# A change to a kernel

A Trainium2 kernel in Tile. Each change is traced through the code before it is run; then its result is given, and at the end why.

## The inputs

From the reference program:

~~~python
kernel_name = 'mk_macaron_d1_jaxref_r8_19b785'
_drawn_inputs = setup_inputs
def setup_inputs(seed: int=0):
    np.random.seed(seed)
    _w = jnp.asarray
    def _L0_attn_setup():
        import jax, jax.numpy as jnp
        from jax import lax
        import numpy as np
        D_MODEL, D_INNER, D_STATE, D_CONV, DT_RANK = (128, 256, 16, 4, 64)
        B, L = (2, 128)
        key = jax.random.key(seed)
        ks = jax.random.split(key, 10)
        s = lambda *sh: 1.0 / np.sqrt(sh[0])
        return {'x': jax.random.normal(ks[0], (B, L, D_MODEL), jnp.float32), 'W_in': jax.random.normal(ks[1], (D_MODEL, 2 * D_INNER), jnp.float32) * s(D_MODEL), 'conv_w': jax.random.normal(ks[2], (D_INNER, D_CONV), jnp.float32) * s(D_CONV), 'conv_b': jax.random.normal(ks[3], (D_INNER,), jnp.float32) * 0.1, 'W_x': jax.random.normal(ks[4], (D_INNER, DT_RANK + 2 * D_STATE), jnp.float32) * s(D_INNER), 'W_dt': jax.random.normal(ks[5], (DT_RANK, D_INNER), jnp.float32) * s(DT_RANK), 'b_dt': jax.random.uniform(ks[6], (D_INNER,), jnp.float32, -4.0, -2.0), 'A_log': jnp.log(jnp.broadcast_to(jnp.arange(1, D_STATE + 1, dtype=jnp.float32), (D_INNER, D_STATE))), 'D_param': jnp.ones((D_INNER,), jnp.float32), 'W_out': jax.random.normal(ks[7], (D_INNER, D_MODEL), jnp.float32) * s(D_INNER)}
    _L0_attn_in = _L0_attn_setup()
    def _L0_ffn_setup():
        import jax, jax.numpy as jnp
        import numpy as np
        B, S, H = (2, 128, 128)
        E, F = (8, 512)
        GATE_TEMP = 0.1
        key = jax.random.key(seed)
        ks = jax.random.split(key, 6)
        s_h = 1.0 / np.sqrt(H)
        s_f = 1.0 / np.sqrt(F)
        return {'hidden_states': jax.random.normal(ks[0], (B, S, H), dtype=jnp.float32), 'w_router': jax.random.normal(ks[1], (H, E), dtype=jnp.float32) * s_h, 'w_gating': jax.random.normal(ks[2], (H, E), dtype=jnp.float32) * s_h, 'w_gate': jax.random.normal(ks[3], (E, H, F), dtype=jnp.float32) * s_h, 'w_up': jax.random.normal(ks[4], (E, H, F), dtype=jnp.float32) * s_h, 'w_down': jax.random.normal(ks[5], (E, F, H), dtype=jnp.float32) * s_f}
    _L0_ffn_in = _L0_ffn_setup()
    _d = {'L0_attn_x': _L0_attn_in['x'], 'L0_attn_W_in': _L0_attn_in['W_in'], 'L0_attn_conv_w': _L0_attn_in['conv_w'], 'L0_attn_conv_b': _L0_attn_in['conv_b'], 'L0_attn_W_x': _L0_attn_in['W_x'], 'L0_attn_W_dt': _L0_attn_in['W_dt'], 'L0_attn_b_dt': _L0_attn_in['b_dt'], 'L0_attn_A_log': _L0_attn_in['A_log'], 'L0_attn_D_param': _L0_attn_in['D_param'], 'L0_attn_W_out': _L0_attn_in['W_out'], 'L0_ffn_w_router': _L0_ffn_in['w_router'], 'L0_ffn_w_gating': _L0_ffn_in['w_gating'], 'L0_ffn_w_gate': _L0_ffn_in['w_gate'], 'L0_ffn_w_up': _L0_ffn_in['w_up'], 'L0_ffn_w_down': _L0_ffn_in['w_down']}
    _x0 = _d['L0_attn_x']
    _d['L0_attn_x'] = jax.random.normal(jax.random.fold_in(jax.random.key(seed), 1), (4, 1024, 128), dtype=_x0.dtype)
    del _x0
    return _d
def setup_inputs(seed=0):
    import zlib
    import numpy as np
    out = dict(_drawn_inputs(seed))
    spreads = {'L0_attn_D_param': (1.0, 0.2)}
    factors = {}
    for name, (base, spread) in spreads.items():
        noise = np.random.default_rng([zlib.crc32(name.encode()), seed]).standard_normal(out[name].shape)
        drawn = base * np.exp(spread * noise) if base else spread * noise
        out[name] = jnp.asarray(drawn.astype(out[name].dtype))
    for name, factor in factors.items():
        out[name] = (out[name] * factor).astype(out[name].dtype)
    return out
~~~

## The kernel

This version passes the check below. Parts that the changes do not touch are left out, as marked.

~~~python
from contextlib import ExitStack
import concourse.bass as bass
import concourse.tile as tile
from concourse import mybir
from concourse.masks import make_identity
from concourse._compat import with_exitstack
F32 = mybir.dt.float32
F32R = mybir.dt.float32r
AF = mybir.ActivationFunctionType
ALU = mybir.AluOpType
AX = mybir.AxisListType
ET = mybir.EngineType
PSUM = bass.MemoryType.PSUM
DRAM = bass.MemoryType.DRAM
HB = 3
BIG = 11
TMP = 3
TOL = 0.4
START = (72, 144, 232, 328, 432, 544, 656, 744)
REST = (4, 9, 17, 19, 23, 25, 29, 35, 37)
FRONT = {0: (5, 7, 8, 15, 16, 18, 21, 27, 29)}
ZT = {0: 11}
SOON = (0, 4, 6, 14, 15)
CALM = (4, 5)
SPR = 1.56
EPI = 130
LOOSE = (-58, -53, -37, -35, -28, -11, 4)
WHEN = {4: (-22, -19, -13, -11, -8, -3, 8), 6: (-45, -42, -29, -27, -20, -11, 6), 14: (-54, -49, -29, -27, -20, -11, 5), 15: (-42, -38, -30, -28, -22, -11, 4)}
WIDE = (0, 16, 32, 32, 32, 16, 8, 16)
EARLY = (-1, 1, 5, 5, 5, 4, 1, 5)
LATE = (-1, 15, 15, 15, 15, 15, 15, 15)
NA = 1
GT = 4
PO = 10
POW = 4
WL = -5
WS = 3
SPL = (*range(1, 9), *range(112, 127))
OWN = 9
CWT0 = 11
FENDS = {0: 8, 1: 9, 9: 9, 15: 8}
OUT = 3
SL = 0.3
LOCK = (1.21, 0.71, 1.18, 0.66)
CAP = 5.8
NEVER = 1e9
WAIT = 12
QUEUE = 9
class Plan:
    def __init__(self):
        self.pe = self.act = self.dve = self.pool = 0.0
        self.table = None
        self.hi, self.lo = [], []
        self.reader = None
        self.locks = []
        self.spare = []
        self.bank = 0.0
    def on_pe(self, cost, after=0.0):
        self.pe = max(self.pe, after) + cost
        return self.pe + 0.1
    def on_act(self, cost, after=0.0, table=None):
        self.act = max(self.act, after)
        if table and table != self.table:
            self.act += 1.29
            self.table = table
        self.act += cost
        return self.act + 0.1
    def on_pool(self, cost, after):
        self.pool = max(self.pool, after)
        self.locks.append((self.pool, self.pool + cost))
        self.pool += cost
        return self.pool + 0.1
    def unlocked(self, t):
        for a, b in self.locks[-12:]:
            if a <= t < b:
                return b
        return t
    def wait_bank(self, name):
        self.pe = max(self.pe, self.bank, self.reader[4] if self.reader else 0.0)
    def bank_free(self):
        r = self.reader
        if r and not r[3]:
            r_at = max(self.act if r in self.spare else self.dve, r[2]) + r[1] + 0.1
        else:
            r_at = r[4] if r else 0.0
        return max(self.bank, r_at)
    def act_put(self, fn, cost, ready, first=False):
        it = [fn, cost, ready, False, None, first]
        self.spare.insert(sum(o[5] for o in self.spare) if first else len(self.spare), it)
        return it
    def act_fill(self, limit):
        while True:
            fits = [o for o in self.spare if max(self.act, o[2]) + o[1] <= limit]
            if not fits:
                return
            self.act_run(min(fits, key=lambda o: max(self.act, o[2])))
    def act_run(self, it):
        self.spare.remove(it)
        it[3], it[4] = True, self.on_act(it[1], it[2])
        it[0]()
    def act_need(self, *its):
        for it in its:
            if not it[3]:
                self.act_run(it)
        return max(it[4] for it in its)
    def put(self, fn, cost, ready=0.0, low=False):
        it = [fn, cost, max(ready, 0.0), False]
        (self.lo if low else self.hi).append(it)
        return it
    def run(self, it):
        q = self.hi if it in self.hi else self.lo
        q.remove(it)
        it[3] = True
        self.dve = max(self.dve, it[2])
        if it[1] in LOCK:
            self.dve = self.unlocked(self.dve)
            self.pool = max(self.pool, self.dve + it[1])
        self.dve += it[1]
        it.append(self.dve + 0.1)
        it[0]()
    def due(self, it):
        t = max(it[2], self.dve)
        return self.unlocked(t) if it[1] in LOCK else t
    def pick(self):
        c = self.hi + self.lo[:1]
        return min(c, key=self.due) if c else None
    def fill(self, limit):
        while True:
            it = self.pick()
            if it is None or self.due(it) >= limit:
                return
            self.run(it)
    def need(self, done):
        while not done():
            assert self.hi or self.lo
            self.run(self.hi[0] if self.hi else self.lo[0])
    def need_lo(self, left):
        while len(self.lo) > left:
            self.run(self.lo[0])
    def now(self, fn, cost, ready, slack):
        self.fill(ready - slack)
        self.dve = max(self.dve, ready) + cost
        fn()
        return self.dve + 0.1
# ... lines 145 to 164 left out
):
    nc = tc.nc
    V, G, S, T = nc.vector, nc.gpsimd, nc.scalar, nc.tensor
    NB, L, H = x_in.shape
    E, _, F = w_gate.shape
    DI = conv_w.shape[0]
    NS = A_log.shape[1]
    R = W_dt.shape[0]
    TB = 512
    J = TB // 128
    NBLK = NB * L // TB
    BPB = L // TB
    FC = F // 128
    ND = DI // 128
    NE2 = 2 * E
    P = 128
    xf = x_in.rearrange("b l h -> (b l) h")
    of = out.rearrange("b l h -> (b l) h")
    const = ctx.enter_context(tc.tile_pool(name="const", bufs=1))
    sb = ctx.enter_context(tc.tile_pool(name="sb", bufs=1))
    ps = ctx.enter_context(tc.tile_pool(name="ps", bufs=1, space=PSUM))
    dr = ctx.enter_context(tc.tile_pool(name="dr", bufs=2, space=DRAM))
    plan = Plan()
    def big(name):
        return sb.tile([P, 2, TB], F32, tag="big", bufs=BIG, name=name)
    def misc(name):
        if plan.reader in plan.spare:
            plan.act_need(plan.reader)
        plan.need(lambda: plan.reader is None or plan.reader[3])
        plan.wait_bank(name)
        return ps.tile([P, TB], F32, tag="misc", bufs=1, name=name)
    assert NBLK == 8
    order = [(1, 0), (1, 1), (1, 2), (1, 3), (2, 0), (1, 4), (2, 1), (1, 5), (2, 2), (1, 6), (1, 7)]
    order += [(2, k) for k in range(3, NBLK)]
    xt, fed, mixed = {}, set(), set()
    def load_x(k):
        t = sb.tile([P, J, H], F32, tag="x", bufs=6, name=f"x_{k}")
        nc.sync.dma_start(
            out=t, in_=xf[k * TB : (k + 1) * TB, :].rearrange("(j p) h -> p j h", p=P)
        )
        xt[k] = t
    load_x(0)
    wrg = sb.tile([P, P], F32, tag="tmp", bufs=TMP, name="wrg")
    V.memset(wrg, 0.0)
    nc.sync.dma_start(out=wrg[:, 0:E], in_=w_router)
    nc.sync.dma_start(out=wrg[:, E:NE2], in_=w_gating)
    ident = const.tile([P, P], F32, name="ident")
    make_identity(nc, ident)
    nhalf = const.tile([P, J], F32, name="nhalf")
    V.memset(nhalf, -0.5)
    minus = const.tile([P, J], F32, name="minus")
    V.memset(minus, -1.0)
    over = const.tile([P, J], F32, name="over")
    eps9 = const.tile([P, J], F32, name="eps9")
    V.memset(over, -1.0 / H)
    V.memset(eps9, 1e-9)
    wrg_h = const.tile([P, P], F32R, name="wrg_h")
    wrg_l = const.tile([P, P], F32R, name="wrg_l")
    def split_router():
        V.tensor_copy(wrg_h, wrg)
        V.tensor_tensor(wrg_l, wrg, wrg_h.bitcast(F32), ALU.subtract)
    wh, wl, wd, raws = {}, {}, {}, {}
    def load_expert(e):
        tag, bufs = (("xc", 1), ("y", 2))[e % 3 > 0]
        raw = sb.tile([P, 2, F], F32, tag=tag, bufs=bufs, name=f"wraw_{e}")
        nc.sync.dma_start(out=raw[:, 0, :], in_=w_gate[e])
        nc.sync.dma_start(out=raw[:, 1, :], in_=w_up[e])
        wd[e] = const.tile([P, FC * H], F32, name=f"wd_{e}")
        nc.sync.dma_start(
            out=wd[e].rearrange("p (c h) -> p c h", c=FC),
            in_=w_down[e].rearrange("(c p) h -> p c h", p=P),
        )
        wh[e] = const.tile([P, 2, F], F32R, name=f"wh_{e}")
        wl[e] = const.tile([P, 2, F], F32R, name=f"wl_{e}")
        raws[e] = raw
    def split_expert(e):
        raw = raws.pop(e)
        if e == 0:
            V.tensor_copy(wh[e], raw)
            V.tensor_tensor(wl[e], raw, wh[e].bitcast(F32), ALU.subtract)
        else:
            S.copy(wh[e], raw)
            plan.put(lambda: V.tensor_tensor(wl[e], raw, wh[e].bitcast(F32), ALU.subtract), 1.21, plan.on_act(1.0))
    win_h = const.tile([P, 2 * DI], F32R, name="win_h")
    win_l = const.tile([P, 2 * DI], F32R, name="win_l")
    w_x_sb = const.tile([P, ND, R + 2 * NS], F32, name="w_x_sb")
    wdt_h = const.tile([P, DI], F32R, name="wdt_h")
    wdt_l = const.tile([P, DI], F32R, name="wdt_l")
    w_out_sb = const.tile([P, ND, H], F32, name="w_out_sb")
    cw_sb = const.tile([P, ND, 4], F32, name="cw_sb")
    cb_sb = const.tile([P, ND], F32, name="cb_sb")
    bdt_sb = const.tile([P, ND], F32, name="bdt_sb")
    A_sb = const.tile([P, ND, NS], F32, name="A_sb")
    D_sb = const.tile([P, ND], F32, name="D_sb")
    st_sb = const.tile([P, ND, NS], F32, name="st_sb")
    def load_mamba():
        w_in_sb = sb.tile([P, 2 * DI], F32, tag="big", bufs=BIG, name="w_in_sb")
        nc.sync.dma_start(out=w_in_sb, in_=W_in)
        nc.sync.dma_start(out=w_x_sb, in_=W_x.rearrange("(d p) n -> p d n", p=P))
        wdt = sb.tile([P, DI], F32, tag="tmp", bufs=TMP, name="wdt")
# ... lines 265 to 271 left out
        def split_dt():
            S.copy(wdt_h, wdt)
            S.activation(wdt_l[R:P, :], wdt[R:P, :], AF.Copy, scale=0.0)
            plan.put(
                lambda: V.tensor_tensor(wdt_l[0:R, :], wdt[0:R, :], wdt_h[0:R, :].bitcast(F32), ALU.subtract), 0.37, plan.act + 0.4
            )
        def split_in():
            S.copy(win_h, w_in_sb)
            plan.put(lambda: V.tensor_tensor(win_l, w_in_sb, win_h.bitcast(F32), ALU.subtract), 0.66, plan.act + 0.1)
        plan.act_put(split_dt, 0.74, plan.pe + 6.0)
        plan.act_put(split_in, 0.58, plan.pe + 6.0)
    def a_neg():
        S.activation(A_sb, A_sb, AF.Exp)
        V.tensor_scalar(A_sb, A_sb, -1.0, None, ALU.mult)
    def norm_stats(src, name, d):
        st = sb.tile([P, J, 6], F32, tag="st", bufs=1, name=f"st_{name}")
        mv = sb.tile([P, J, 2], F32, tag="mv", bufs=1, name=f"mv_{name}")
        rs = sb.tile([P, J], F32, tag="rs", bufs=2, name=f"rs_{name}")
        for j in range(J):
            V.bn_stats(st[:, j, :], src[:, j, :])
        for j in range(J):
            V.bn_aggr(mv[:, j, :], st[:, j, :])
        nb = sb.tile([P, J], F32, tag="nb", bufs=2, name=f"nb_{name}")
        d["xn"] = sb.tile([P, J, H], F32, tag="xn", bufs=2, name=f"xn_{name}")
        d["rs"], d["nb"] = rs, nb
        if name != "f1_0":
            G.tensor_scalar(rs, mv[:, :, 1], 1e-5, None, ALU.add)
            G.tensor_tensor(rs, rs, nhalf, ALU.pow)
            G.tensor_tensor(nb, mv[:, :, 0], rs, ALU.mult)
            G.tensor_tensor(nb, nb, minus, ALU.mult)
            d["nb_at"] = plan.on_pool(2.2, plan.dve)
            return
        V.tensor_scalar(rs, mv[:, :, 1], 1e-5, None, ALU.add)
        G.tensor_tensor(rs, rs, nhalf, ALU.pow)
        V.scalar_tensor_tensor(nb, mv[:, :, 0], -1.0, rs, ALU.mult, ALU.mult)
        d["nb_at"] = plan.on_pool(2.2, plan.dve)
    def mean_on_act(src, name, d, sums=None):
        xn = d["xn"] = sb.tile([P, J, H], F32, tag="xn", bufs=2, name=f"xn_{name}")
        nm = sb.tile([P, J], F32, tag="nm", bufs=2, name=f"nm_{name}")
        rs = sb.tile([P, J], F32, tag="rs", bufs=2, name=f"rs_{name}")
        nb = sb.tile([P, J], F32, tag="nb", bufs=2, name=f"nb_{name}")
        left = [J, J]
        if sums is None:
            sums = sb.tile([P, J], F32, tag="sums", bufs=3, name=f"sums_{name}")
            def total(j):
                S.activation(xn[:, j, :], src[:, j, :], AF.Copy, accum_out=sums[:, j : j + 1])
                left[0] -= 1
                if not left[0]:
                    shifted(plan.act)
            d["stat"] = [plan.act_put(lambda j=j: total(j), 0.42, plan.pe) for j in range(J)]
        def shifted(at):
            G.tensor_tensor(nm, sums, over, ALU.mult)
            at = plan.on_pool(0.5, at)
            d["stat"] = [plan.act_put(lambda j=j: square(j), 0.42, at) for j in range(J)]
        def square(j):
            S.activation(
                xn[:, j, :], src[:, j, :], AF.Square, bias=nm[:, j : j + 1], accum_out=rs[:, j : j + 1]
            )
            left[1] -= 1
            if not left[1]:
                G.tensor_scalar(rs, rs, 1.0 / H, 1e-5, ALU.mult, ALU.add)
                G.tensor_tensor(rs, rs, nhalf, ALU.pow)
                G.tensor_tensor(nb, nm, rs, ALU.mult)
                d["rs"], d["nb"], d["nb_at"] = rs, nb, plan.on_pool(2.0, plan.act)
        if "stat" not in d:
            shifted(plan.dve)
    def stats_done(d):
        while "stat" in d and "nb" not in d:
            plan.act_need(*d["stat"])
        plan.need(lambda: "nb" in d)
    def normalize(src, d, name):
        xn, rs, nb = d["xn"], d["rs"], d["nb"]
        def run(j):
            S.activation(
                xn[:, j, :], src[:, j, :], AF.Identity,
                bias=nb[:, j : j + 1], scale=rs[:, j : j + 1],
            )
        d["xn_it"] = [plan.act_put(lambda j=j: run(j), 0.385, d["nb_at"]) for j in range(J)]
    sums = {}
    def add_summed(x, more, what, k):
        t = sums[what, k] = sb.tile([P, J], F32, tag="sums", bufs=3, name=f"sums_{what}_{k}")
        for j in range(J):
            V.scalar_tensor_tensor(
                x[:, j, :], more[:, j * H : (j + 1) * H], 1.0, x[:, j, :], ALU.mult, ALU.add, accum_out=t[:, j : j + 1]
            )
    def transposed(xn, name, after):
        pt = misc(f"pt_{name}")
        for j in range(J):
            T.transpose(pt[:, j * P : (j + 1) * P], xn[:, j, :], ident)
        return pt, plan.on_pe(0.11 * J, after)
    ffn, wds = {}, {}
    silu_at, h_at = {}, {}
    def ffn_events(s):
        kind, k = order[s]
        d = ffn[s] = {}
        nm = f"f{kind}_{k}"
        def ln():
            plan.need(lambda: kind == 1 or k in mixed)
            if s in SOON:
                it = plan.put(lambda: norm_stats(xt[k], nm, d), 1.15)
                if s == 0:
                    plan.run(it)
            else:
                mean_on_act(xt[k], nm, d, sums.pop(("mixed", k), None))
        def nrm():
            stats_done(d)
            normalize(xt[k], d, nm)
        def tr():
            pt, at = transposed(d["xn"], nm, plan.act_need(*d["xn_it"]))
            xh = d["xh"] = sb.tile([P, TB], F32R, tag="xh", bufs=2, name=f"xh_{nm}")
            xl = sb.tile([P, TB], F32R, tag="xl", bufs=2, name=f"xl_{nm}")
            S.copy(xh, pt)
            def low():
                V.tensor_tensor(xl, pt, xh.bitcast(F32), ALU.subtract)
                d["xl"] = xl
            plan.reader = d["low"] = plan.put(low, 0.6, plan.on_act(0.6, at))
        def logits():
            plan.need(lambda: "xl" in d)
            if s == 0:
                split_router()
            xh, xl = d["xh"], d["xl"]
            lt = misc(f"lt_{nm}")
            T.matmul(lt, wrg_h, xh, start=True, stop=False)
            T.matmul(lt, wrg_h, xl, start=False, stop=False)
            T.matmul(lt, wrg_l, xh, start=False, stop=True)
            ls = d["ls"] = sb.tile([NE2, TB], F32, tag="tmp", bufs=TMP, name=f"ls_{nm}")
            t = plan.on_pe(0.7, d["low"][4])
            plan.reader = d["ls_it"] = plan.act_put(lambda: S.copy(ls, lt[0:NE2, :]), 0.6, t)
        def logits2():
# ... lines 401 to 408 left out
            mx = sb.tile([P, J, 2], F32, tag="mx", bufs=2, name=f"mx_{nm}")
            ex = sb.tile([P, J, 2, E], F32, tag="ex", bufs=2, name=f"ex_{nm}")
            def shift():
                V.tensor_reduce(mx, lv, AX.X, ALU.max)
                V.tensor_tensor(
                    ex, lv, mx.unsqueeze(3).to_broadcast([P, J, 2, E]), ALU.subtract
                )
                d["ex"] = ex
            plan.reader = plan.put(shift, 0.3, plan.on_pe(0.3, ls_at))
        def burst(alone=True):
            if "exp" in d:
                return
# ... lines 421 to 431 left out
        def cw1():
            ex = d["exp"]
            sm = sb.tile([P, J, 2], F32, tag="sm", bufs=2, name=f"sm_{nm}")
            c = sb.tile([P, J, E], F32, tag="cw", bufs=2, name=f"cw_{nm}")
            cs = sb.tile([P, J], F32, tag="cs", bufs=2, name=f"cs_{nm}")
            V.tensor_reduce(sm, ex, AX.X, ALU.add)
            pr = sb.tile([P, J], F32, tag="pr", bufs=2, name=f"pr_{nm}")
# ... lines 439 to 441 left out
            def cw2():
                V.tensor_reduce(cs, c, AX.X, ALU.add)
                G.tensor_tensor(cs, cs, pr, ALU.add)
                G.tensor_tensor(cs, cs, cs, ALU.add)
                plan.put(cw3, 0.2, plan.on_pool(0.6, plan.dve + 0.1))
            def cw3():
                V.reciprocal(cs, cs)
                G.tensor_tensor(c, c, cs.unsqueeze(2).to_broadcast([P, J, E]), ALU.mult)
                d["cw"] = c
                d["cw_at"] = plan.on_pool(0.4, plan.dve + 0.1)
            plan.put(cw2, 0.25, plan.on_pool(1.0, plan.dve + 0.1))
        def cwt():
# ... lines 454 to 456 left out
            ct = sb.tile([J * E, P], F32, tag="ct", bufs=1, name=f"ct_{nm}")
# ... lines 458 to 460 left out
            cd = d["cd"] = dr.tile([E, TB], F32, tag="cd", bufs=2, name=f"cd_{nm}")
            for j in range(J):
                nc.sync.dma_start(out=cd[:, j * P : (j + 1) * P], in_=ct[j * E : (j + 1) * E, :])
            for e in range(2):
                load_cw(s, e)
            for f in d.pop("late", []):
                f()
        free = plan.bank_free
        if s == 0:
            return [(0, ln), (0, lambda: split_expert(0)), (0, nrm), (0, tr), (1, logits), (3, logits2), (4, burst), (CWT0, cwt, lambda: max(free(), d.get("cw_at", NEVER)))]
        ln_at, nrm_at, tr_at, lg_at, lg2_at, bu_at, cwt_at = WHEN.get(s, LOOSE)
        return [
            (ln_at - (8 if kind == 1 and s > 1 else 0), ln, lambda: 0.0 if kind == 1 or k in mixed else NEVER),
            (nrm_at, nrm, lambda: d.get("nb_at", NEVER)),
            (tr_at, tr, lambda: max(free(), max(i[4] or NEVER for i in d["xn_it"]))),
            (lg_at, logits, lambda: max(free(), d["low"][4] if d["low"][3] else NEVER)),
            (lg2_at, logits2, lambda: max(free(), d["ls_it"][4] or NEVER)),
            (lg2_at + 2, lambda: riders.append(lambda: burst(False)), lambda: 0.0 if "ex" in d else NEVER),
# ... lines 479 to 481 left out
    def load_cw(s, e):
        d = ffn[s]
        kind, k = order[s]
        t = sb.tile([P, TB], F32, tag="cwb", bufs=3, name=f"cwb_{kind}_{k}_{e}")
        nc.sync.dma_start(out=t, in_=d["cd"][e, :].partition_broadcast(P))
        d["cwb", e] = t
        d["cwb_at", e] = max(plan.pe, d["cd_at"]) + 2.6
    def split(s, e):
        return s * E + e in SPL
    def gate_part(s, c):
        d = ffn[s]
        kind, k = order[s]
        e, f = divmod(c, FC)
        assert e not in raws
        plan.need(lambda: "xl" in d)
        nm = f"{kind}_{k}_{c}"
        if f == 2 and s * E + e + 1 in SPL:
            x = (e + 1) % E
            ws = wds[s * E + e + 1] = {}
            ws["w"] = sb.tile([P, 2, FC * H], F32R, tag="big", bufs=BIG, name=f"wds_{s}_{e}")
            def high():
                S.copy(ws["w"][:, 0, :], wd[x])
                ws["wl"] = plan.put(
                    lambda: V.tensor_tensor(ws["w"][:, 1, :], wd[x], ws["w"][:, 0, :].bitcast(F32), ALU.subtract), 0.66, plan.act + 0.1
                )
# ... lines 507 to 515 left out
        h = d["hp"] = sb.tile([P, 2, TB], F32, tag="h", bufs=HB, name=f"h_{nm}")
        S.activation(h, pg, AF.Silu)
        silu_at[g] = plan.on_act(1.06, t, "silu")
    def half_products(s, c, i, tag, nm):
        d = ffn[s]
        e, f = divmod(c, FC)
        o = ps.tile([P, 2, TB], F32, tag=tag, bufs=1, name=f"{tag}_{nm}")
        for q in range(2):
            cols = slice((f + q) * P, (f + q + 1) * P)
            T.matmul(o[:, q, :], wh[e][:, i, cols], d["xh"], start=True, stop=False)
            T.matmul(o[:, q, :], wh[e][:, i, cols], d["xl"], start=False, stop=False)
            T.matmul(o[:, q, :], wl[e][:, i, cols], d["xh"], start=False, stop=True)
        return o
    def up_part(s, c):
        d = ffn[s]
        kind, k = order[s]
        e, f = divmod(c, FC)
        nm = f"{kind}_{k}_{c}"
        g = s * GPS * FC + c
        h = d["hp"]
        pu = half_products(s, c, 1, "pu", nm)
        t = max(silu_at[g], plan.on_pe(1.38, h_at.get(g - 2, 0.0)))
        def mul():
            V.tensor_tensor(h, h, pu, ALU.mult)
        h_at[g] = d["h_at", c] = d["h_at", c + 1] = plan.now(mul, 1.17, t, SL)
        if split(s, e):
            hh = sb.tile([P, 2, TB], F32R, tag="big", bufs=BIG, name=f"hh_{nm}")
            hl = sb.tile([P, 2, TB], F32R, tag="big", bufs=BIG, name=f"hl_{nm}")
            def high():
                S.copy(hh, h)
                d["hl", c] = d["hl", c + 1] = plan.put(
                    lambda: V.tensor_tensor(hl, h, hh.bitcast(F32), ALU.subtract), 1.18, plan.act + 0.1
                )
            d["hh", c] = d["hh", c + 1] = plan.act_put(high, 1.0, h_at[g], True)
            d["h", c] = d["h", c + 1] = hh, hl
        else:
            d["h", c] = (h[:, 0, :],)
            d["h", c + 1] = (h[:, 1, :],)
    def down(s, c):
# ... lines 555 to 557 left out
        if f == 0:
            for o in list(ffn.values()):
                if "take" in o:
                    plan.act_need(o["take"])
            d["pd"] = ps.tile([P, TB], F32, tag="pd", bufs=1, name=f"pd_{kind}_{k}_{e}")
        h = d.pop(("h", c))
        cols = slice(f * H, (f + 1) * H)
        if len(h) == 2:
            ws = wds[s * E + e]
            w = ws["w"]
# ... lines 568 to 577 left out
            else:
                plan.need(lambda: d["hl", c][3])
                for q in range(2):
                    T.matmul(
                        d["pd"], w[:, 0, (f + q - 1) * H : (f + q) * H], h[1][:, q, :],
                        start=False, stop=(f == FC - 1 and q == 1),
                    )
                t = plan.on_pe(0.46, d["hl", c][4])
        elif (s, e) == (len(order) - 1, E - 1) and f >= FC - 2:
            d["rest"] = d.get("rest", ()) + h
            if f == FC - 1:
                for q in range(2):
                    part = slice(q * TB // 2, (q + 1) * TB // 2)
                    for g in (f - 1, f):
                        T.matmul(
                            d["pd"][:, part], wd[e][:, g * H : (g + 1) * H], d["rest"][g - f + 1][:, part],
                            start=False, stop=(q == 1 and g == f),
                        )
            t = plan.on_pe(0.86, d["h_at", c])
        else:
            T.matmul(d["pd"], wd[e][:, cols], h[0], start=(f == 0), stop=(f == FC - 1))
            t = plan.on_pe(0.86, d["h_at", c])
        if f < FC - 1:
            return
        pd = d["pd"]
        edge = (s, e) == (len(order) - 1, E - 1)
        own = s * E + e < OWN or s == len(order) - 1
        def take():
            if e == 0:
                t = d["acc"] = sb.tile([P, TB], F32, tag="acc", bufs=2, name=f"acc_{kind}_{k}")
            else:
                t = sb.tile([P, TB], F32, tag="tmp", bufs=TMP, name=f"tmp_{kind}_{k}_{e}")
            S.copy(t, pd)
            def weight():
# ... lines 612 to 615 left out
                G_ = V if own else G
# ... lines 617 to 622 left out
                if e == E - 1:
                    d["tail"] = True
                    pool_run(None)
            if ("cwb", e) in d:
                weight()
            else:
                d.setdefault("late", []).append(weight)
        if edge:
            finish(d, pd, k)
        else:
            d["take"] = plan.act_put(take, 0.58, t, True)
    def finish(d, pd, k):
        cwb = d.pop(("cwb", E - 1))
        acc, x = d["acc"], xt[k]
        plan.need(lambda: not plan.hi and not plan.lo)
        pool_need(d["sum"])
        tmp = sb.tile([P, TB], F32, tag="tmp", bufs=TMP, name="tmp_end")
        ends = []
        for q in range(2):
            part = slice(q * TB // 2, (q + 1) * TB // 2)
            V.tensor_tensor(tmp[:, part], pd[:, part], cwb[:, part], ALU.mult)
            V.tensor_tensor(acc[:, part], acc[:, part], tmp[:, part], ALU.add)
            pt = ps.tile([P, 2, TB], F32, tag=("pg", "pu")[q], bufs=1, name=f"end_{q}")
            for j in range(J // 2):
                at = q * TB // 2 + j * P
                T.transpose(pt[:, 0, j * P : (j + 1) * P], acc[:, at : at + P], ident)
            ends.append(pt)
        for q in range(2):
            js = slice(q * J // 2, (q + 1) * J // 2)
            V.tensor_tensor(
                x[:, js, :], x[:, js, :], ends[q][:, 0, 0 : TB // 2].rearrange("p (j h) -> p j h", h=H), ALU.add
            )
            lo = k * TB + q * TB // 2
            nc.sync.dma_start(out=of[lo : lo + TB // 2, :].rearrange("(j p) h -> p j h", p=P), in_=x[:, js, :])
    def summed(s):
        it = ffn[s].get("sum")
        return it[4] if it and it[3] and "tail" in ffn[s] else NEVER
    def ffn_end(s):
        kind, k = order[s]
        d = ffn.pop(s)
        if "take" in d:
            plan.act_need(d["take"])
        at = pool_need(d["sum"])
        pt = misc(f"fo_{kind}_{k}")
        for j in range(J):
            T.transpose(pt[:, j * P : (j + 1) * P], d["acc"][:, j * P : (j + 1) * P], ident)
        x = xt[k]
        def upd():
            fed.add(k)
            if kind == 1 and k in CALM:
                add_summed(x, pt, "fed", k)
            else:
                V.tensor_tensor(x, x, pt.rearrange("p (j h) -> p j h", j=J), ALU.add)
                nc.sync.dma_start(
                    out=of[k * TB : (k + 1) * TB, :].rearrange("(j p) h -> p j h", p=P), in_=x
                )
        plan.reader = plan.put(upd, 0.9 if kind == 1 and k in CALM else 0.68, plan.on_pe(0.44, at))
# ... lines 680 to 682 left out
    def pump():
        while ahead["free"] and ahead["next"] < NBLK * NS and ahead["next"] // NS in stored:
            k, n = divmod(ahead["next"], NS)
            t = sb.tile([P, 2, TB], F32, tag="bcb", bufs=3, name=f"bcb_m{k}_{n}")
            nc.sync.dma_start(out=t, in_=stored[k]["bc"][:, n, :].partition_broadcast(P))
            stored[k]["bcb", n] = t
            ahead["next"] += 1
            ahead["free"] -= 1
    riders, slot, burst_at, want = [], [0], [-1], set()
    pend, credit = [], [0.0]
    def pool_put(fn, cost, ready, first=False):
        it = [fn, cost, ready, False, None, first]
        pend.insert(sum(o[5] for o in pend) if first else len(pend), it)
        if not plan.lo:
            pool_run(None)
        return it
    def pool_run(after):
        credit[0] = min(credit[0] + CAP, CAP)
        while pend and (after is None or credit[0] > 0.0):
            pool_one(after)
    def pool_one(after):
        it = pend.pop(0)
        credit[0] -= it[1]
        ins = it[0]()
        it[3], it[4] = True, plan.on_pool(it[1], max(it[2], plan.dve))
        if after is not None:
            tc.add_manual_dep(
                ins.ins, after.ins.name, mybir.DependencyInfo(mybir.DependencyClass.Sync, mybir.DependencyReason.DATA),
                reason="shared SBUF port",
            )
    def pool_need(it):
        if it not in pend:
            plan.need(lambda: it[3])
        while not it[3]:
            pool_one(None)
        return it[4]
    def mamba_events(k):
# ... lines 720 to 722 left out
        last = k % BPB == BPB - 1
        def ln():
            plan.need(lambda: k in fed)
            if k not in CALM:
                plan.put(lambda: norm_stats(xt[k], nm, d), 1.15)
            else:
                mean_on_act(xt[k], nm, d, sums.pop(("fed", k)))
        def nrm():
            stats_done(d)
            normalize(xt[k], d, nm)
        def tr():
            pt, at = transposed(d["xn"], nm, plan.act_need(*d["xn_it"]))
            xh = d["xh"] = sb.tile([P, TB], F32R, tag="mxh", bufs=1, name=f"xh_{nm}")
            xl = d["xl"] = sb.tile([P, TB], F32R, tag="mxl", bufs=1, name=f"xl_{nm}")
            S.copy(xh, pt)
            def low():
                V.tensor_tensor(xl, pt, xh.bitcast(F32), ALU.subtract)
            plan.reader = d["xlow"] = plan.put(low, 0.69, plan.on_act(0.6, at))
        def projected(pi, i):
            cols = slice(i * P, (i + 1) * P)
            T.matmul(pi, win_h[:, cols], d["xh"], start=True, stop=False)
            T.matmul(pi, win_l[:, cols], d["xh"], start=False, stop=False)
            T.matmul(pi, win_h[:, cols], d["xl"], start=False, stop=True)
            return plan.on_pe(0.69, d["xlow"][4])
        def inproj():
            xs = sb.tile([P, ND, TB + 3], F32, tag="xs", bufs=1, name=f"xs_{nm}")
            if first:
                G.memset(xs[:, :, 0:3], 0.0)
            else:
                G.tensor_copy(xs[:, :, 0:3], carry["halo"])
            d["xs"] = xs
        def xsproj(i):
            xs = d["xs"]
            d["xsp"] = i + 1
            plan.need(lambda: d["xlow"][3])
            pi = misc(f"xs{i}_{nm}")
            at = projected(pi, i)
            S.copy(xs[:, i, 3:], pi)
            plan.bank = plan.on_act(0.6, at)
            if i == ND - 1 and not last:
                carry["halo"] = sb.tile([P, ND, 3], F32, tag="halo", bufs=1, name=f"halo_{nm}")
                G.tensor_copy(carry["halo"], xs[:, :, TB : TB + 3])
# ... lines 765 to 769 left out
            def first_tap():
                S.activation(
                    cv[:, i, :], xs[:, i, 0:TB], AF.Identity,
                    bias=cb_sb[:, i : i + 1], scale=cw_sb[:, i, 0:1],
                )
                plan.put(lambda: tap(1), 0.71, plan.act + 0.61)
            it = plan.act_put(first_tap, 0.61, 0.0)
            d.setdefault("cv_it", []).append(it)
            def tap(q):
                V.scalar_tensor_tensor(
                    cv[:, i, :], xs[:, i, q : q + TB], cw_sb[:, i, q : q + 1], cv[:, i, :],
                    ALU.mult, ALU.add,
                )
                if q < 3:
                    plan.put(lambda: tap(q + 1), 0.71)
                else:
                    d["conv"] = d.get("conv", 0) + 1
                    d["cv_at"] = plan.dve + 0.1
        def act():
            plan.act_need(*d["cv_it"])
            plan.need(lambda: d.get("conv") == ND)
            at = d["cv_at"]
            xc = d["xc"] = sb.tile([P, ND, TB], F32, tag="xc", bufs=1, name=f"xc_{nm}")
            S.activation(xc, d["cv"], AF.Silu)
            d["xc_at"] = plan.on_act(1.05, at, "silu")
        def xproj():
# ... lines 796 to 798 left out
            dbs = d["dbs"] = sb.tile([P, TB], F32R, tag="dbs", bufs=1, name=f"dbs_{nm}")
            db = sb.tile([R + 2 * NS, TB], F32, tag="mxh", bufs=1, name=f"db_{nm}")
# ... lines 801 to 803 left out
            plan.on_act(0.6)
            def low():
                V.tensor_tensor(dbs[R:P, :], pb[0:R, :], dbs[0:R, :].bitcast(F32), ALU.subtract)
            plan.bank = plan.act + 0.1
            plan.reader = d["low"] = plan.put(low, 0.6, at)
            bc = d["bc"] = dr.tile([2, NS, TB], F32, tag="bc", bufs=2, name=f"bc_{nm}")
# ... lines 810 to 812 left out
        def dtproj(i):
            pv = misc(f"v{i}_{nm}")
            plan.need(lambda: d["low"][3])
            T.matmul(pv, wdt_h[:, i * P : (i + 1) * P], d["dbs"], start=True, stop=False)
            T.matmul(pv, wdt_l[:, i * P : (i + 1) * P], d["dbs"], start=False, stop=True)
            if i == 0:
                d["dt"] = big(f"dt_{nm}")
            S.activation(d["dt"][:, i, :], pv, AF.Identity, bias=bdt_sb[:, i : i + 1])
            d["dtp"] = i + 1
            plan.bank = plan.on_act(0.69, plan.on_pe(0.46, d["low"][4]))
        def softplus():
            want.discard(k)
            burst_at[0] = slot[0]
            S.activation(d["dt"], d["dt"], AF.Softplus)
            d["spt"] = plan.on_act(1.08, 0.0, "softplus")
        def dtfin():
            dx = d["dx"] = big(f"dx_{nm}")
            d["dx_it"] = plan.put(lambda: V.tensor_tensor(dx, d["dt"], d["xc"], ALU.mult), 1.14, d["spt"]) if fast else pool_put(lambda: G.tensor_tensor(dx, d["dt"], d["xc"], ALU.mult), 2.4, d["spt"])
            y = d["y"] = sb.tile([P, ND, TB], F32, tag="y", bufs=2, name=f"y_{nm}")
            d["y_it"] = [
                plan.act_put(lambda i=i: S.activation(y[:, i, :], d["xc"][:, i, :], AF.Copy, scale=D_sb[:, i : i + 1]), 0.61, 0.0)
                for i in range(ND)
            ]
# ... lines 836 to 848 left out
        def prod(n):
            bcb = d["bcb", n]
            hb = d["hb"] = ps.tile([P, ND, TB], F32, tag="hb", bufs=1, name=f"hb_{nm}_{n}")
            mul = V.tensor_tensor(hb, d["dx"], bcb[:, 0:1, :].to_broadcast([P, ND, TB]), ALU.mult)
            pool_run(mul)
        def step(n, i):
            hb = d["hb"]
            da = d["da", n]
            V.tensor_tensor_scan(
                hb[:, i, :], da[:, i, :], hb[:, i, :],
                0.0 if first else st_sb[:, i, n : n + 1], ALU.mult, ALU.add,
            )
# ... lines 861 to 873 left out
        def zproj(i):
                if i == 0:
                    d["zs"] = big(f"zs_{nm}")
                zs = d["zs"]
                d["zp"] = i + 1
                pz = misc(f"z{i}_{nm}")
                at = projected(pz, ND + i)
                S.activation(zs[:, i, :], pz, AF.Silu)
                plan.bank = plan.on_act(0.6, at, "silu")
        def gate():
            assert d["zp"] == ND
            d["yg"] = d.pop("zs")
            plan.need(lambda: "scanned" in d)
            if quick:
                def mul():
                    V.tensor_tensor(d["yg"], d["yg"], d["y"], ALU.mult)
                at = pool_need(d["scanned"])
                d["gated"] = plan.put(mul, 1.14, at)
                return
            d["gated"] = pool_put(lambda: G.tensor_tensor(d["yg"], d["yg"], d["y"], ALU.mult), 2.4, plan.dve)
# ... lines 894 to 907 left out
            def upd():
                if order.index((2, k)) in SOON:
                    V.tensor_tensor(x, x, po.rearrange("p (j h) -> p j h", j=J), ALU.add)
                else:
                    add_summed(x, po, "mixed", k)
                mixed.add(k)
# ... lines 914 to 917 left out
        free = plan.bank_free
# ... lines 919 to 922 left out
        def quiet():
            if d.get("dtp") != ND or slot[0] % 8 != 5:
                return False
            want.add(k)
            return burst_at[0] < slot[0]
# ... lines 928 to 946 left out
        def turn():
            fits = "dx_it" in d and slot[0] % 8 == 5 and burst_at[0] < slot[0]
            return 0.0 if fits and not want and len(plan.lo) <= QUEUE else NEVER
        for q in range(NS // 2):
            def two(q=q):
                burst_at[0] = slot[0]
                while riders:
                    riders.pop(0)()
                exps(2 * q)
                exps(2 * q + 1)
# ... lines 957 to 961 left out
        def gated_at():
            return (d["gated"][4] if d["gated"][3] else NEVER) if "gated" in d else NEVER
        return front, mid, back
    chains = []
    def add(base, evs, wait=WAIT):
        chains.append([(max(0, base + ev[0]), wait, *ev[1:]) for ev in evs])
    def run_events(t):
        slot[0] = t
        plan.fill(plan.pe)
        for ch in chains:
            while ch and ch[0][0] <= t:
                at, wait, f = ch[0][:3]
                if len(ch[0]) > 3 and t - at < wait and ch[0][3]() > plan.pe + 0.15:
                    break
                ch.pop(0)
                f()
        chains[:] = [ch for ch in chains if ch]
    GPS = E
    add(0, [(0, lambda: load_expert(0))])
    for s in range(len(order)):
        add(8 * GPS * s, ffn_events(s))
        kind, k = order[s]
        if kind == 1 and k + 1 < NBLK:
            add(8 * GPS * s, [(2 if s == 0 else -12, lambda k=k: load_x(k + 1))])
        if s < len(order) - 1:
            add(8 * GPS * (s + 1), [(FENDS.get(s, 16), lambda s=s: ffn_end(s), lambda s=s: max(plan.bank_free(), summed(s)))])
    for k in range(NBLK):
        front, mid, back = mamba_events(k)
        add(START[k], front)
        add(START[k], mid, 99)
        add(START[k], back)
    for e in range(1, E):
        add(8 * (e - 1), [(WL, lambda e=e: load_expert(e)), (WS, lambda e=e: split_expert(e))])
    add(8 * E, [(-24, load_mamba)])
    S.preload_act_table_set("natural_log_exp_and_others")
    nst = len(order) * GPS * FC
    done = 0
    with tc.manual_schedule(engines={ET.PE, ET.Activation, ET.DVE, ET.Pool, ET.SP}):
# ... lines 1000 to 1022 left out
_INS = [
# ... lines 1024 to 1027 left out
_OUTS = [((4, 1024, 128), "float32")]
def kernel(**inputs):
# ... lines 1030 to 1036 left out
    for name in _INS:
        a = _np.ascontiguousarray(inputs[name])
        arrays[f"in_{name}_dram"] = a
        args.append(nc.dram_tensor(f"in_{name}_dram", a.shape, _mybir.dt.from_np(a.dtype), kind="ExternalInput").ap())
    for i, (shape, dtype) in enumerate(_OUTS):
        dt = _mybir.dt.from_np(_np.dtype(dtype))
        args.append(nc.dram_tensor(f"out_{i}_dram", shape, dt, kind="ExternalOutput").ap())
# ... lines 1044 to 1048 left out
~~~

## The check

Each version is built for the chip and then run in the instruction-level simulator with its race detector on. The run must end, and the outputs must be finite and agree with the reference within bounds. A version can fail by a data race, a semaphore race, a deadlock, NaN or inf, wrong values, a read of memory that it has not written, or a refusal by the build. The simulator fills memory that was never written with NaN and refuses most reads of bytes that still belong to an earlier tile. Tile gives a tile its slot at its first write; tiles of one tag take their slots in the order in which the code first writes them, while other ready work may be reordered; a deadlock over slots is found when the kernel is built.

## Change 1, to the kernel above

~~~diff
--- before.py
+++ after.py
@@ -35,7 +35,7 @@
 POW = 4
 WL = -5
 WS = 3
-SPL = (*range(1, 9), *range(112, 127))
+SPL = (*range(1, 10), *range(112, 127))
 OWN = 9
 CWT0 = 11
 FENDS = {0: 8, 1: 9, 9: 9, 15: 8}
@@ -204,10 +204,16 @@
         )
         xt[k] = t
     load_x(0)
+    blank = sb.tile([P, P], F32, tag="big", bufs=BIG, name="blank")
+    V.memset(blank, 0.0)
+    idle = ps.tile([P, P], F32, tag="pd", bufs=1, name="idle")
+    for i in range(12):
+        T.matmul(idle, blank, blank, start=True, stop=True)
     wrg = sb.tile([P, P], F32, tag="tmp", bufs=TMP, name="wrg")
     V.memset(wrg, 0.0)
-    nc.sync.dma_start(out=wrg[:, 0:E], in_=w_router)
-    nc.sync.dma_start(out=wrg[:, E:NE2], in_=w_gating)
+    def load_router():
+        nc.sync.dma_start(out=wrg[:, 0:E], in_=w_router)
+        nc.sync.dma_start(out=wrg[:, E:NE2], in_=w_gating)
     ident = const.tile([P, P], F32, name="ident")
     make_identity(nc, ident)
     nhalf = const.tile([P, J], F32, name="nhalf")
@@ -223,12 +229,14 @@
     def split_router():
         V.tensor_copy(wrg_h, wrg)
         V.tensor_tensor(wrg_l, wrg, wrg_h.bitcast(F32), ALU.subtract)
-    wh, wl, wd, raws = {}, {}, {}, {}
+    wh, wl, wd, raws, cast = {}, {}, {}, {}, {}
     def load_expert(e):
         tag, bufs = (("xc", 1), ("y", 2))[e % 3 > 0]
         raw = sb.tile([P, 2, F], F32, tag=tag, bufs=bufs, name=f"wraw_{e}")
         nc.sync.dma_start(out=raw[:, 0, :], in_=w_gate[e])
         nc.sync.dma_start(out=raw[:, 1, :], in_=w_up[e])
+        if e == 0:
+            load_router()
         wd[e] = const.tile([P, FC * H], F32, name=f"wd_{e}")
         nc.sync.dma_start(
             out=wd[e].rearrange("p (c h) -> p c h", c=FC),
@@ -237,14 +245,13 @@
         wh[e] = const.tile([P, 2, F], F32R, name=f"wh_{e}")
         wl[e] = const.tile([P, 2, F], F32R, name=f"wl_{e}")
         raws[e] = raw
+    def split_first(i):
+        V.tensor_copy(wh[0][:, i, :], raws[0][:, i, :])
+        V.tensor_tensor(wl[0][:, i, :], raws[0][:, i, :], wh[0][:, i, :].bitcast(F32), ALU.subtract)
     def split_expert(e):
         raw = raws.pop(e)
-        if e == 0:
-            V.tensor_copy(wh[e], raw)
-            V.tensor_tensor(wl[e], raw, wh[e].bitcast(F32), ALU.subtract)
-        else:
-            S.copy(wh[e], raw)
-            plan.put(lambda: V.tensor_tensor(wl[e], raw, wh[e].bitcast(F32), ALU.subtract), 1.21, plan.on_act(1.0))
+        plan.put(lambda: V.tensor_copy(wh[e], raw), 0.69, plan.pe)
+        cast[e] = plan.put(lambda: V.tensor_tensor(wl[e], raw, wh[e].bitcast(F32), ALU.subtract), 1.21, plan.pe)
     win_h = const.tile([P, 2 * DI], F32R, name="win_h")
     win_l = const.tile([P, 2 * DI], F32R, name="win_l")
     w_x_sb = const.tile([P, ND, R + 2 * NS], F32, name="w_x_sb")
@@ -282,7 +289,7 @@
         plan.act_put(split_in, 0.58, plan.pe + 6.0)
     def a_neg():
         S.activation(A_sb, A_sb, AF.Exp)
-        V.tensor_scalar(A_sb, A_sb, -1.0, None, ALU.mult)
+        S.activation(A_sb, A_sb, AF.Copy, scale=-1.0)
     def norm_stats(src, name, d):
         st = sb.tile([P, J, 6], F32, tag="st", bufs=1, name=f"st_{name}")
         mv = sb.tile([P, J, 2], F32, tag="mv", bufs=1, name=f"mv_{name}")
@@ -303,6 +310,7 @@
             return
         V.tensor_scalar(rs, mv[:, :, 1], 1e-5, None, ALU.add)
         G.tensor_tensor(rs, rs, nhalf, ALU.pow)
+        split_first(0)
         V.scalar_tensor_tensor(nb, mv[:, :, 0], -1.0, rs, ALU.mult, ALU.mult)
         d["nb_at"] = plan.on_pool(2.2, plan.dve)
     def mean_on_act(src, name, d, sums=None):
@@ -346,6 +354,11 @@
                 xn[:, j, :], src[:, j, :], AF.Identity,
                 bias=nb[:, j : j + 1], scale=rs[:, j : j + 1],
             )
+        if name == "f1_0":
+            for j in range(2):
+                V.tensor_scalar(xn[:, j, :], src[:, j, :], rs[:, j : j + 1], nb[:, j : j + 1], ALU.mult, ALU.add)
+            d["xn_it"] = [plan.act_put(lambda j=j: run(j), 0.385, d["nb_at"]) for j in range(2, J)]
+            return
         d["xn_it"] = [plan.act_put(lambda j=j: run(j), 0.385, d["nb_at"]) for j in range(J)]
     sums = {}
     def add_summed(x, more, what, k):
@@ -381,14 +394,19 @@
             xh = d["xh"] = sb.tile([P, TB], F32R, tag="xh", bufs=2, name=f"xh_{nm}")
             xl = sb.tile([P, TB], F32R, tag="xl", bufs=2, name=f"xl_{nm}")
             S.copy(xh, pt)
+            if s == 0:
+                S.copy(wh[0][:, 1, :], raws[0][:, 1, :])
             def low():
                 V.tensor_tensor(xl, pt, xh.bitcast(F32), ALU.subtract)
                 d["xl"] = xl
             plan.reader = d["low"] = plan.put(low, 0.6, plan.on_act(0.6, at))
+            if s == 0:
+                plan.run(d["low"])
+                split_router()
+                raw = raws.pop(0)
+                V.tensor_tensor(wl[0][:, 1, :], raw[:, 1, :], wh[0][:, 1, :].bitcast(F32), ALU.subtract)
         def logits():
             plan.need(lambda: "xl" in d)
-            if s == 0:
-                split_router()
             xh, xl = d["xh"], d["xl"]
             lt = misc(f"lt_{nm}")
             T.matmul(lt, wrg_h, xh, start=True, stop=False)
@@ -467,7 +485,7 @@
                 f()
         free = plan.bank_free
         if s == 0:
-            return [(0, ln), (0, lambda: split_expert(0)), (0, nrm), (0, tr), (1, logits), (3, logits2), (4, burst), (CWT0, cwt, lambda: max(free(), d.get("cw_at", NEVER)))]
+            return [(0, ln), (0, nrm), (0, tr), (1, logits), (3, logits2), (4, burst), (CWT0, cwt, lambda: max(free(), d.get("cw_at", NEVER)))]
         ln_at, nrm_at, tr_at, lg_at, lg2_at, bu_at, cwt_at = WHEN.get(s, LOOSE)
         return [
             (ln_at - (8 if kind == 1 and s > 1 else 0), ln, lambda: 0.0 if kind == 1 or k in mixed else NEVER),
@@ -494,6 +512,8 @@
         e, f = divmod(c, FC)
         assert e not in raws
         plan.need(lambda: "xl" in d)
+        if e in cast:
+            plan.need(lambda: cast[e][3])
         nm = f"{kind}_{k}_{c}"
         if f == 2 and s * E + e + 1 in SPL:
             x = (e + 1) % E
@@ -520,11 +540,18 @@
         d = ffn[s]
         e, f = divmod(c, FC)
         o = ps.tile([P, 2, TB], F32, tag=tag, bufs=1, name=f"{tag}_{nm}")
+        cols = [slice((f + q) * P, (f + q + 1) * P) for q in range(2)]
+        if (s, c, i) == (0, 0, 0):
+            for q in range(2):
+                T.matmul(o[:, q, :], wh[e][:, i, cols[q]], d["xh"], start=True, stop=False)
+                T.matmul(o[:, q, :], wl[e][:, i, cols[q]], d["xh"], start=False, stop=False)
+            for q in range(2):
+                T.matmul(o[:, q, :], wh[e][:, i, cols[q]], d["xl"], start=False, stop=True)
+            return o
         for q in range(2):
-            cols = slice((f + q) * P, (f + q + 1) * P)
-            T.matmul(o[:, q, :], wh[e][:, i, cols], d["xh"], start=True, stop=False)
-            T.matmul(o[:, q, :], wh[e][:, i, cols], d["xl"], start=False, stop=False)
-            T.matmul(o[:, q, :], wl[e][:, i, cols], d["xh"], start=False, stop=True)
+            T.matmul(o[:, q, :], wh[e][:, i, cols[q]], d["xh"], start=True, stop=False)
+            T.matmul(o[:, q, :], wh[e][:, i, cols[q]], d["xl"], start=False, stop=False)
+            T.matmul(o[:, q, :], wl[e][:, i, cols[q]], d["xh"], start=False, stop=True)
         return o
     def up_part(s, c):
         d = ffn[s]
@@ -560,6 +587,8 @@
                 if "take" in o:
                     plan.act_need(o["take"])
             d["pd"] = ps.tile([P, TB], F32, tag="pd", bufs=1, name=f"pd_{kind}_{k}_{e}")
+            if (s, e) == (len(order) - 1, E - 1):
+                d["pds"] = d["pd"], misc("pd_end")
         h = d.pop(("h", c))
         cols = slice(f * H, (f + 1) * H)
         if len(h) == 2:
@@ -583,15 +612,15 @@
                         start=False, stop=(f == FC - 1 and q == 1),
                     )
                 t = plan.on_pe(0.46, d["hl", c][4])
-        elif (s, e) == (len(order) - 1, E - 1) and f >= FC - 2:
+        elif (s, e) == (len(order) - 1, E - 1):
             d["rest"] = d.get("rest", ()) + h
-            if f == FC - 1:
+            if f % 2:
                 for q in range(2):
                     part = slice(q * TB // 2, (q + 1) * TB // 2)
                     for g in (f - 1, f):
                         T.matmul(
-                            d["pd"][:, part], wd[e][:, g * H : (g + 1) * H], d["rest"][g - f + 1][:, part],
-                            start=False, stop=(q == 1 and g == f),
+                            d["pds"][q][:, 0 : TB // 2], wd[e][:, g * H : (g + 1) * H], d["rest"][g][:, part],
+                            start=(g == 0), stop=(g == FC - 1),
                         )
             t = plan.on_pe(0.86, d["h_at", c])
         else:
@@ -628,24 +657,23 @@
             else:
                 d.setdefault("late", []).append(weight)
         if edge:
-            finish(d, pd, k)
+            finish(d, d["pds"], k)
         else:
             d["take"] = plan.act_put(take, 0.58, t, True)
-    def finish(d, pd, k):
+    def finish(d, pds, k):
         cwb = d.pop(("cwb", E - 1))
         acc, x = d["acc"], xt[k]
         plan.need(lambda: not plan.hi and not plan.lo)
         pool_need(d["sum"])
-        tmp = sb.tile([P, TB], F32, tag="tmp", bufs=TMP, name="tmp_end")
         ends = []
         for q in range(2):
             part = slice(q * TB // 2, (q + 1) * TB // 2)
-            V.tensor_tensor(tmp[:, part], pd[:, part], cwb[:, part], ALU.mult)
-            V.tensor_tensor(acc[:, part], acc[:, part], tmp[:, part], ALU.add)
+            tmp = sb.tile([P, TB // 2], F32, tag="big", bufs=BIG, name=f"tmp_end{q}")
+            V.tensor_tensor(tmp, pds[q][:, 0 : TB // 2], cwb[:, part], ALU.mult)
+            V.tensor_tensor(tmp, acc[:, part], tmp, ALU.add)
             pt = ps.tile([P, 2, TB], F32, tag=("pg", "pu")[q], bufs=1, name=f"end_{q}")
             for j in range(J // 2):
-                at = q * TB // 2 + j * P
-                T.transpose(pt[:, 0, j * P : (j + 1) * P], acc[:, at : at + P], ident)
+                T.transpose(pt[:, 0, j * P : (j + 1) * P], tmp[:, j * P : (j + 1) * P], ident)
             ends.append(pt)
         for q in range(2):
             js = slice(q * J // 2, (q + 1) * J // 2)
@@ -982,7 +1010,7 @@
         add(8 * GPS * s, ffn_events(s))
         kind, k = order[s]
         if kind == 1 and k + 1 < NBLK:
-            add(8 * GPS * s, [(2 if s == 0 else -12, lambda k=k: load_x(k + 1))])
+            add(8 * GPS * s, [(0 if s == 0 else -12, lambda k=k: load_x(k + 1))])
         if s < len(order) - 1:
             add(8 * GPS * (s + 1), [(FENDS.get(s, 16), lambda s=s: ffn_end(s), lambda s=s: max(plan.bank_free(), summed(s)))])
     for k in range(NBLK):
@@ -993,7 +1021,8 @@
     for e in range(1, E):
         add(8 * (e - 1), [(WL, lambda e=e: load_expert(e)), (WS, lambda e=e: split_expert(e))])
     add(8 * E, [(-24, load_mamba)])
-    S.preload_act_table_set("natural_log_exp_and_others")
+    S.preload_act_table_set("silu_and_others")
+    plan.table = "silu"
     nst = len(order) * GPS * FC
     done = 0
     with tc.manual_schedule(engines={ET.PE, ET.Activation, ET.DVE, ET.Pool, ET.SP}):
~~~

### Trace

**1. Hunks in order.**
- `SPL` gains unit 9.
- `blank` (tag "big") and `idle` (PSUM tag "pd") feed 12 warm-up matmuls.
- The router DMAs move into `load_expert(0)`.
- `split_first` is new. `split_expert` now puts both halves on the Vector list and records `cast[e]`.
- `a_neg` does its negation on Scalar.
- `norm_stats` for f1_0 splits half 0 of expert 0. `normalize` does j=0,1 on Vector.
- `tr` at s=0 copies half 1, runs `low`, splits the router and pops `raws[0]`.
- Event 0 loses `split_expert(0)`. `gate_part` needs `cast[e]`.
- `half_products` reorders (0,0,0).
- The last unit uses two PSUM banks, `pd` and `misc("pd_end")`. `finish` reads both, with its temporaries in "big".
- `load_x(1)` moves to slot 0. The preloaded table set changes.

**2. Warm-up.** `V.memset(blank, 0.0)` covers all 128x128 values before the matmuls read them. Both operands are F32 in SBUF, and the 512-byte rows of `idle` fit one bank. No later code reads `idle`. The next "pd" tile is unit 0's, written by the same PE queue. The PSUM tags printed are misc 1, pg 2, pu 2, pd 1 and hb 2, which makes 8 banks, with no new tag.

**3. Router.** Is `wrg` zeroed before the DMAs? The memset is written at setup, the DMAs in `load_expert(0)`, and `split_router` in `tr`. The chain holding `load_expert(0)` is added before `ffn_events(0)`, so at slot 0 the order is memset, DMA, read. Columns 16 to 127 keep zeros.

**4. Expert 0.** `ln` at s=0 calls `plan.run(it)` at once, so `split_first(0)` finds `raws[0]` and writes `wh[0][:,0,:]` and `wl[0][:,0,:]`. In `tr`, `S.copy(wh[0][:, 1, :], raws[0][:, 1, :])` and then the Vector subtraction fill half 1. All four halves are written, and `raws.pop(0)` satisfies `assert e not in raws`. `cast` has no key 0, and `if e in cast` guards that. `plan.run(d["low"])` appends index 4, which `logits` reads.

**5. Normalisation.** `V.tensor_scalar(xn[:, j, :], src..., rs, nb, mult, add)` takes two [P,1] F32 pointer scalars of one dtype, which is legal. j=0,1 run on Vector and j=2,3 through `range(2, J)` on Scalar, so all four blocks are written before the transposes. `rs` comes from GpSimd and `nb` from Vector. The accesses go through tiles, so the waits are generated.

**6. Experts 1 to 7.** Could the subtraction be emitted before the copy that writes `wh[e]`? Both have ready time `plan.pe`. The copy (0.69) is due at `max(ready, dve)`, and the subtraction (1.21, in `LOCK`) is never due earlier. `min` keeps the first on a tie, and `need` takes `hi[0]`. The copy goes first.
Could a matmul read `wh[e]` before either is emitted? `plan.need(lambda: cast[e][3])` precedes every gate, and up follows gate.

**7. Raw slots.** Tag "y" has 2 slots: e=1 loads at slot 0, e=2 at 3, e=4 at 19, e=5 at 27, e=7 at 43. The slot of e=1 is reused at 19, while unit 1's gate near slot 8 has forced its reads. e=2 is forced near 16, before 27. Tag "xc" has e=0 read at slot 0, e=3 loading at 11 and forced near 24, and e=6 loading at 35. The mamba tiles of these tags come after slot 72, beyond the e=6 and e=7 gates near 48 and 56. No late reader is stranded behind a reuse.

**8. Unit 9 split.** At s=1, e=0, f=2, `x = 1` and `wd[1]` is long loaded. The unit takes one weight tile and two hh/hl pairs of "big", the same kind of use as unit 8. It spans slots 72 to 79. Mamba block 0 starts at 72, but the third-to-last stages in `FRONT` are at offsets 21 to 29, and `big("dt_…")` follows xproj. The allocation of `cv` is left out, though conv follows `inproj` and `xsproj`. `w_in_sb` was loaded near slot 40. Eleven slots look ample, though the exact peak cannot be formed with lines of `down` and conv left out.
Unit 9 is not below `OWN`, so its weighting is on GpSimd. Units 112 to 119 already pair split with that branch.

**9. First gate product.** For each q the matmuls are wh·xh with start, wl·xh, then wh·xl with stop. Row q is 512 F32, exactly one bank, so q=1's start clears only its own bank. All three terms are present.

**10. Last unit.** Unit 127 is (15,7), outside `SPL`, so the new `elif` handles f=0..3. At f=1, g is 0,1 and `rest` has 2 entries. At f=3, g is 2,3 and `rest` has 4. For each q there is one start at g=0 and one stop at g=3. The Trainium skill's PSUM page says a `first_mm` matmul clears the whole 2 KiB bank. Here q=0 is in `pd` and q=1 in the misc bank, so neither start wipes the other's sum. The two h tiles fit `HB = 3`.

**11. Misc bank held.** Would another misc tile be requested between f=1 and f=3, stalling PE behind `pd_end`? `ffn_end(14)` is at 960+16=976 and is forced by 988. `cwt` of s=15 is at 964, forced by 976. Mamba 7 must finish before (2,7) can use `mixed`. Unit 127 begins at 1016, and no `ffn_end(15)` is added. None remains. `misc()` also drains the previous reader before allocating.

**12. `finish`.** `tmp` is [P,256]; `pds[q][:, 0:256]` times `cwb[:, part]` has a single PSUM input. The addition takes `acc[:, part]`, and the transposes index `tmp` locally at 0 and 128, matching the former `at` values. Mamba's "big" tiles are finished by then. pg and pu readers precede this.

**13. Remaining places.** `AF.Copy` with scale=-1.0 after Exp gives -exp(A_log), in place on one queue with tile dependencies. `load_x(1)` uses the second of six slots. The Trainium skill's page on ScalarE sets says cheap functions are in every set, so the early copies are served. It does not list `silu_and_others`, so whether the builder accepts that name is not settled by printed lines. A later Exp has its set loaded before it, since that page says a load is normally placed before every activation that needs one.

**14. Weighing.** No printed line yields a fault. The riskiest new access is `pd_end` in the sole misc bank, closed by the event slots in step 11 and by `misc`'s own drain. Residual doubt lies in the table-set name, the shifted planner order and the omitted "big" users. The forecast is a pass.

Verdict before the run: it passes the check (chance of passing: 83 in 100).

### Result

The version passed the check.

## Why change 1 passed

A near version read memory that it had not written, or went out of bounds:

~~~text
RuntimeError: Attempt to read data for sbuf tensor wl_7_626 (id: 131) accessed memory that's uninitialized
~~~

From that version to this one:

~~~diff
--- before.py
+++ after.py
@@ -36,5 +36,5 @@
 WL = -5
 WS = 3
-SPL = (*range(1, 9), *range(110, 127))
+SPL = (*range(1, 10), *range(112, 127))
 OWN = 9
 CWT0 = 11
@@ -230,5 +230,5 @@
         V.tensor_copy(wrg_h, wrg)
         V.tensor_tensor(wrg_l, wrg, wrg_h.bitcast(F32), ALU.subtract)
-    wh, wl, wd, raws = {}, {}, {}, {}
+    wh, wl, wd, raws, cast = {}, {}, {}, {}, {}
     def load_expert(e):
         tag, bufs = (("xc", 1), ("y", 2))[e % 3 > 0]
@@ -252,5 +252,5 @@
         raw = raws.pop(e)
         plan.put(lambda: V.tensor_copy(wh[e], raw), 0.69, plan.pe)
-        plan.put(lambda: V.tensor_tensor(wl[e], raw, wh[e].bitcast(F32), ALU.subtract), 1.21, plan.pe)
+        cast[e] = plan.put(lambda: V.tensor_tensor(wl[e], raw, wh[e].bitcast(F32), ALU.subtract), 1.21, plan.pe)
     win_h = const.tile([P, 2 * DI], F32R, name="win_h")
     win_l = const.tile([P, 2 * DI], F32R, name="win_l")
@@ -513,4 +513,6 @@
         assert e not in raws
         plan.need(lambda: "xl" in d)
+        if e in cast:
+            plan.need(lambda: cast[e][3])
         nm = f"{kind}_{k}_{c}"
         if f == 2 and s * E + e + 1 in SPL:
~~~

The easiest place to break is expert weights 1 to 7. The change has both halves of the split on the deferred Vector list, where the low half already was: `plan.put(lambda: V.tensor_copy(wh[e], raw), 0.69, plan.pe)`, then the subtraction that writes `wl[e]`. Before it, `S.copy(wh[e], raw)` was emitted at once and only the subtraction was deferred. An item on the list is no instruction until the planner runs it, so a gate matmul could be emitted ahead of the write. Tile orders accesses that exist; it cannot wait for a writer that comes later in program order.

In `gate_part`, `plan.need(lambda: cast[e][3])` drains the list until the subtraction has been issued. The copy stands before it and is never due later, so both writes precede the first read.

The near version puts the same two items but keeps no handle and has no such `need`. Its message names `wl_7_626`, the low half of expert 7, as read uninitialized, which fits that gap. The matmul is not named, so the reading pair is likely. `SPL` also differs and shifts the plan; a run with the guard alone changed was not run. The deciding rule comes from the code's deferred list, and the message bears it out.

On a chip. No chip run of this version is shown, and a pass in the simulator leaves that open.

The trace in hindsight. The forecast was right. Step 6 decided it: it asked whether a matmul could read `wh[e]` before either item is emitted and closed that with the `cast[e][3]` line, though it asked only of `wh[e]`, while the near run failed on the low half; the same line covers both.

Step 14 named `pd_end` as the riskiest access; the near run points to the deferred weight split.

Step 8 rested on left-out lines: the allocation of `cv` and the use of the `FRONT` offsets. Step 6's "up follows gate" leans on a main loop that is not printed. The pass settles for build and simulator the doubts on the name `silu_and_others`, the eleven "big" slots and the shifted planner order.

To carry over. When a change moves a tile's write from immediate emission onto a deferred work list, check that each first reader forces that item, and everything it depends on, to be emitted before the reader's own instruction.
